# A change to a kernel

A Trainium2 kernel in raw Bass. Each change is traced through the code before it is run; then its result is given, and at the end why.

## The inputs

From the reference program:

~~~python
kernel_name = 'mk_gnn_resnorm_d1_gnn_r8_f7e9a5'
_drawn_inputs = setup_inputs
def setup_inputs(seed: int=0):
    np.random.seed(seed)
    _w = jnp.asarray
    def _rec_inputs():
        import jax
        import jax.numpy as jnp
        _gk = jax.random.key(seed)
        x = -0.000202 + 1 * jax.random.normal(jax.random.fold_in(_gk, 1), (12500, 64), jnp.float32)
        src = jax.random.randint(jax.random.fold_in(_gk, 2), (400000,), 0, 12500, jnp.int32)
        dst = jax.random.randint(jax.random.fold_in(_gk, 3), (400000,), 0, 12500, jnp.int32)
        _o = jnp.argsort(dst, stable=True)
        src = src[_o]
        dst = dst[_o]
        edge_attr_64 = -8.16379e-05 + 0.999858 * jax.random.normal(jax.random.fold_in(_gk, 12), (400000, 64), jnp.float32)
        edge_weight1 = jax.random.uniform(jax.random.fold_in(_gk, 13), (400000, 1), jnp.float32, 0.0, 0.999999)
        return (x, src, dst, edge_attr_64, edge_weight1)
    x, src, dst, edge_attr_64, edge_weight1 = _rec_inputs()
    def _L0_gnn_setup():
        import jax, jax.numpy as jnp
        import numpy as np
        N_SRC = 12500
        N_DST = 12500
        N_EDGES = 200000
        HID = 64
        key = jax.random.key(seed)
        ks = jax.random.split(key, 7)
        feat_src = jax.random.normal(ks[0], (N_SRC, HID), dtype=jnp.float32)
        review_feat = jax.random.normal(ks[1], (N_EDGES, HID), dtype=jnp.float32)
        edge_w = jax.random.uniform(ks[2], (N_EDGES, 1), dtype=jnp.float32)
        bound = float(np.sqrt(6.0 / (HID + HID)))
        node_w = jax.random.uniform(ks[3], (HID, HID), dtype=jnp.float32, minval=-bound, maxval=bound)
        review_w = jax.random.uniform(ks[4], (HID, HID), dtype=jnp.float32, minval=-bound, maxval=bound)
        src_idx = jax.random.randint(ks[5], (N_EDGES,), 0, N_SRC, dtype=jnp.int32)
        dst_idx = jax.random.randint(ks[6], (N_EDGES,), 0, N_DST, dtype=jnp.int32)
        return {'feat_src': feat_src, 'review_feat': review_feat, 'edge_w': edge_w, 'node_w': node_w, 'review_w': review_w, 'src_idx': src_idx, 'dst_idx': dst_idx}
    _L0_gnn_all = _L0_gnn_setup()
    _L0_gnn_in = {k: v for k, v in _L0_gnn_all.items() if k in ('node_w', 'review_w')}
    del _L0_gnn_all
    return {'x': x, 'src': src, 'dst': dst, 'edge_attr_64': edge_attr_64, 'edge_weight1': edge_weight1, 'L0_gnn_node_w': _L0_gnn_in['node_w'], 'L0_gnn_review_w': _L0_gnn_in['review_w']}
def setup_inputs(seed=0):
    import zlib
    import numpy as np
    out = dict(_drawn_inputs(seed))
    spreads = {}
    factors = {}
    for name, (base, spread) in spreads.items():
        noise = np.random.default_rng([zlib.crc32(name.encode()), seed]).standard_normal(out[name].shape)
        drawn = base * np.exp(spread * noise) if base else spread * noise
        out[name] = jnp.asarray(drawn.astype(out[name].dtype))
    for name, factor in factors.items():
        out[name] = (out[name] * factor).astype(out[name].dtype)
    return out
~~~

## The kernel

This version passes the check below.

~~~python
from contextlib import ExitStack
import concourse.bass as bass
from concourse import mybir
ALU = mybir.AluOpType
ACT = mybir.ActivationFunctionType
F32 = mybir.dt.float32
F16 = mybir.dt.float16
BF16 = mybir.dt.bfloat16
I32 = mybir.dt.int32
U32 = mybir.dt.uint32
AX_X = mybir.AxisListType.X
P = 128
LO_BITS = 7
TILES = 25
SLOTS = 4
PARTS = 5
PART_BUFS = 3
WIN = 128
WIN_SHIFT = 7
GT = 18
HOT_BUFS = 3
SPAN = 7
CHUNKS = 88
STEPS = (2, 1, 2, 1, 2)
LAST_STEPS = (2, 2, 2, 2, 2, 2)
LATE_CHUNKS = 2
LN_EPS = 1e-5
def build(nc, x, src, dst, attr, weight, node_w, review_w, out):
    NODES, F = x.shape
    EDGES = src.shape[0]
    CHUNK = P * TILES
    ALL_CHUNKS = EDGES // CHUNK
    GROUP = GT * P
    COUNTED_FROM = CHUNKS * CHUNK
    COUNTED = (EDGES - COUNTED_FROM) // P
    GROUPS = (COUNTED - 1) // GT + 1
    GT0 = COUNTED - (GROUPS - 1) * GT
    PER_PART = TILES // PARTS
    NS = GT * SPAN
    HI = (NODES - 1) // P + 1
    HALF = HI * SPAN // 2
    ROUND_CHUNKS, ROUND_GROUPS = sum(STEPS), len(STEPS)
    ROUNDS = (GROUPS - 1 - len(LAST_STEPS)) // ROUND_GROUPS
    last_chunks = list(range(ROUNDS * ROUND_CHUNKS, CHUNKS - LATE_CHUNKS))
    last_steps = [(g, [last_chunks.pop(0) for _ in range(n)])
                  for g, n in enumerate(LAST_STEPS, ROUNDS * ROUND_GROUPS + 1)]
    assert EDGES == ALL_CHUNKS * CHUNK and 2 * F == P and SLOTS == 4 and ROUND_CHUNKS % SLOTS == 0
    assert last_steps[-1][0] == GROUPS - 1 and len(last_steps) >= 2 and last_chunks
    assert GT0 >= HOT_BUFS and GT % HOT_BUFS == 0
    assert TILES == PARTS * PER_PART and WIN == 1 << WIN_SHIFT and P == 1 << LO_BITS
    assert HI % 2 == 0 and HALF <= 512 and HI * SPAN <= 2048 and NS <= P and ALL_CHUNKS <= P
    MAX_WINDOWS = (NODES - 1) // WIN + 1
    ALL_WINDOWS = MAX_WINDOWS * ALL_CHUNKS
    late_rows = range(((CHUNKS - LATE_CHUNKS) * NODES // ALL_CHUNKS - WIN) // P,
                      (CHUNKS * NODES // ALL_CHUNKS + 2 * WIN) // P + 1)
    LATE_NODES = (late_rows[0] * P, (late_rows[-1] + 1) * P)
    J = 8
    middle = late_rows[len(late_rows) // 2]
    edges = sorted({*range(0, late_rows[0], J), late_rows[0], middle, *range(late_rows[-1] + 1, HI, J), HI})
    blocks = [(h, until - h) for h, until in zip(edges, edges[1:])]
    BLOCKS = len(blocks)
    late = [b for b, (h, _) in enumerate(blocks) if h in late_rows]
    early = [b for b in range(BLOCKS) if b not in late]
    ACT_BLOCKS = len(early) // 2 + 1
    assert late_rows[-1] + 1 < NODES // P and late_rows[0] > 0
    BY_P = NODES // P
    G_DST_DMAS = 1 + (GT - 1) // GT0 + 1
    with ExitStack() as ctx:
        def sb(name, shape, dt=F32):
            return ctx.enter_context(nc.sbuf_tensor(name, shape, dt))
        def ps(name, shape, dt=F32):
            return ctx.enter_context(nc.psum_tensor(name, shape, dt))
        def sem(name):
            return ctx.enter_context(nc.semaphore(name))
        sums = sb("sums", [P, NODES + WIN])
        rows = sb("rows", [P, SLOTS, TILES, 2 * F])
        src_sb = [sb(f"src{s}", [P, TILES], I32) for s in range(SLOTS)]
        dst_sb = [sb(f"dst{s}", [P, TILES], I32) for s in range(SLOTS)]
        w_sb = [sb(f"w{s}", [P, TILES]) for s in range(SLOTS)]
        dst_left = sb("dst_left", [P, TILES])
        scatter = sb("scatter", [P, PART_BUFS, PER_PART, WIN])
        x_tab = sb("x_tab", [P, HI, F])
        counts = sb("counts", [P, HI, NS])
        g_idx = sb("g_idx", [GT, 2, P], I32)
        g_w = sb("g_w", [GT, P])
        g_attr = sb("g_attr", [P, GT, F])
        hi_lo = sb("hi_lo", [GT, 2, P], I32)
        tile_first = sb("tile_first", [GT, 1])
        w_cut = sb("w_cut", [GT, 2, P], BF16)
        KEY, LO, W1, W2, REL, W0 = range(6)
        packed = sb("packed", [GT, W0, P])
        cols = sb("cols", [P, W0 + 1, GT])
        slot_rel = sb("slot_rel", [NS, 1])
        slot_no = sb("slot_no", [NS, 1])
        spread = sb("spread", [GT, NS])
        hot_key = [sb(f"hot_key{b}", [P, HI * SPAN], BF16) for b in range(HOT_BUFS)]
        hot_lo = [sb(f"hot_lo{b}", [P, 3, P], BF16) for b in range(HOT_BUFS)]
        hot_rel = sb("hot_rel", [P, GT, SPAN])
        x_sums = sb("x_sums", [P, NS])
        attr_sums = sb("attr_sums", [P, NS])
        fold = sb("fold", [P, F])
        slot_rows = sb("slot_rows", [NS, 2 * F])
        slot_scatter = sb("slot_scatter", [NS, WIN])
        column = sb("column", [P, WIN])
        count16 = sb("count16", [P, HI * SPAN], F16)
        ident = sb("ident", [P, P])
        eps = sb("eps", [P, 1])
        lo_all = sb("lo_all", [P, ALL_CHUNKS])
        base_tab = sb("base_tab", [1, ALL_CHUNKS], I32)
        window_tab = sb("window_tab", [1, ALL_CHUNKS + 1], I32)
        group_tab = sb("group_tab", [1, GROUPS], I32)
        flag_tab = sb("flag_tab", [1, 2], I32)
        room = counts[:, :, :].rearrange("p h n -> p (h n)")
        def part(at, np_, shape, dt=F32):
            size = 1
            for n in shape:
                size *= n
            flat = room[0:np_, at:at + size]
            flat = flat.bitcast(dt) if dt != F32 else flat
            return at + size, flat.rearrange("p (a b) -> p a b", a=shape[0])
        at, dst_i = part(0, ALL_CHUNKS, [1, CHUNK], I32)
        at, ones = part(at, P, [1, P])
        at, lo_diag = part(at, ALL_CHUNKS, [1, ALL_CHUNKS])
        at, lo_hi_col = part(at, ALL_CHUNKS, [1, 2])
        at, lo_hi_row = part(at, 1, [2, ALL_CHUNKS])
        at, windows_i = part(at, 1, [2, ALL_CHUNKS], I32)
        at, windows_f = part(at, 1, [2, ALL_CHUNKS])
        at, g_dst = part(at, GROUPS, [GT, P], I32)
        at, g_lo_hi = part(at, GROUPS, [2, GT])
        at, g_wide = part(at, GROUPS, [2, GT])
        at, g_bad = part(at, GROUPS, [1, 8])
        at, slot_far = part(at, NS, [2, GT])
        at, g_row = part(at, 1, [1, GROUPS])
        at, g_worst = part(at, 1, [1, 2])
        at, calm = part(at, 1, [4, LATE_CHUNKS])
        assert at <= HI * NS
        w_both = sb("w_both", [F, 2 * F])
        w_t = sb("w_t", [2 * F, 2 * F])
        w_mean = sb("w_mean", [2 * F, 1])
        x_total = sb("x_total", [P, HI])
        size = 2 * J * F
        square = room[:, 0:size].rearrange("p (b j f) -> p b j f", b=2, j=J)
        var, std, rstd = (room[:, size + n * HI:size + (n + 1) * HI] for n in range(3))
        window_ps = ps("window_ps", [P, 512])
        count_ps = [ps(f"count_ps{b}", [P, 2, 512]) for b in range(2)]
        x_sums_ps = ps("x_sums_ps", [P, 512])
        attr_ps = ps("attr_ps", [P, 512])
        turn_ps = ps("turn_ps", [P, 512])
        table_ps, row_ps, w_t_ps = count_ps[0][:, 0, :], count_ps[0][:, 1, :], count_ps[1][:, 1, :]
        out_ps = [count_ps[b][:, :, :].rearrange("p a (j f) -> p (a j) f", f=2 * F) for b in range(2)]
        slot_rows_ps = x_sums_ps[0:NS, P:P + 2 * F]
        slot_window_ps = turn_ps[:, 256:256 + WIN]
        REL_COL = (W0 + 1) * GT
        dst_loaded = sem("dst_loaded")
        g_dst_loaded = sem("g_dst_loaded")
        w_loaded = sem("w_loaded")
        x_tab_loaded = sem("x_tab_loaded")
        pool_made = sem("pool_made")
        consts_ready = sem("consts_ready")
        dve_step = sem("dve_step")
        col_ready = sem("col_ready")
        rows_turned = sem("rows_turned")
        tables_ready = sem("tables_ready")
        w_turned = sem("w_turned")
        w_t_ready = sem("w_t_ready")
        src_landed = [sem(f"src_landed{s}") for s in range(SLOTS)]
        edge_landed = [sem(f"edge_landed{s}") for s in range(SLOTS)]
        gathers_begun = sem("gathers_begun")
        gathered = [[sem(f"gathered{s}_{q}") for q in range(PARTS)] for s in range(SLOTS)]
        slot_free = [sem(f"slot_free{s}") for s in range(SLOTS)]
        scatter_ready = [sem(f"scatter_ready{q}") for q in range(PARTS)]
        part_used = [sem(f"part_used{q}") for q in range(PARTS - PART_BUFS)]
        window_summed = sem("window_summed")
        window_added = sem("window_added")
        left_ready = sem("left_ready")
        g_rows_landed = sem("g_rows_landed")
        g_attr_landed = sem("g_attr_landed")
        prepared = sem("prepared")
        prep_step = sem("prep_step")
        turned = sem("turned")
        cols_ready = sem("cols_ready")
        hot_rel_ready = sem("hot_rel_ready")
        hot_ready = sem("hot_ready")
        counted = sem("counted")
        counts_read = sem("counts_read")
        attr_read = sem("attr_read")
        x_summed = sem("x_summed")
        x_read = sem("x_read")
        slots_turned = sem("slots_turned")
        slots_read = sem("slots_read")
        slots_hot = sem("slots_hot")
        slots_multiplied = sem("slots_multiplied")
        slots_added = sem("slots_added")
        sums_ready = sem("sums_ready")
        out_multiplied = sem("out_multiplied")
        out_added = sem("out_added")
        totals_ready = sem("totals_ready")
        centred = sem("centred")
        squared = sem("squared")
        var_ready = sem("var_ready")
        std_ready = sem("std_ready")
        rstd_ready = sem("rstd_ready")
        act_scaled = sem("act_scaled")
        pool_scaled = sem("pool_scaled")
        stored = sem("stored")
        block = ctx.enter_context(nc.Block())
        def by_partition(dram, c):
            return dram[bass.ds(c * CHUNK, CHUNK)].rearrange("(p k) -> p k", k=TILES)
        def tiles_of(g):
            return GT0 if isinstance(g, int) and g == 0 else GT
        def edges_of(g):
            if isinstance(g, int) and g == 0:
                return bass.ds(COUNTED_FROM, GT0 * P)
            return bass.ds(COUNTED_FROM + GT0 * P + (g - 1) * GROUP, GROUP)
        def tiles_before(g):
            return 0 if isinstance(g, int) and g == 0 else (g - 1) * GT + GT0
        weights = weight.rearrange("e a -> (e a)")
        def is_narrow(eng):
            return eng.value_load(flag_tab[0:1, 0:1], min_val=0, max_val=1)
        def is_calm(eng):
            return eng.value_load(flag_tab[0:1, 1:2], min_val=0, max_val=1)
        def at_slot(c):
            return c, c % SLOTS, c // SLOTS
        def round_steps(r):
            i = 0
            for n, size in enumerate(STEPS):
                chunks = [(r * ROUND_CHUNKS + k, k % SLOTS, r * (ROUND_CHUNKS // SLOTS) + k // SLOTS)
                          for k in range(i, i + size)]
                yield r * ROUND_GROUPS + n + 1, chunks
                i += size
        def each_chunk(eng, first, until, do):
            rounds = range(-(-first // SLOTS), until // SLOTS)
            for c in range(first, rounds[0] * SLOTS):
                do(*at_slot(c))
            with eng.Fori(rounds[0], rounds[-1] + 1) as r:
                for s in range(SLOTS):
                    do(r * SLOTS + s, s, r)
            for c in range((rounds[-1] + 1) * SLOTS, until):
                do(*at_slot(c))
        @block.sync
        def _(sp):
            def load_src(c, s):
                sp.dma_start(src_sb[s][:, :], by_partition(src, c)).then_inc(src_landed[s], 16)
            def load_rest(c, s):
                sp.dma_start(dst_sb[s][:, :], by_partition(dst, c)).then_inc(edge_landed[s], 16)
                sp.dma_start(w_sb[s][:, :], by_partition(weights, c)).then_inc(edge_landed[s], 16)
                sp.dma_start(rows[:, s, :, F:2 * F],
                             attr[bass.ds(c * CHUNK, CHUNK), :].rearrange("(p k) f -> p k f", k=TILES)
                             ).then_inc(edge_landed[s], 16)
            def load_chunk(c, s, r):
                sp.wait_ge(slot_free[s], r + 1)
                load_src(c, s)
                load_rest(c, s)
            for s in range(SLOTS):
                load_src(s, s)
            sp.dma_start(dst_i[:, 0, :], dst.rearrange("(c e) -> c e", e=CHUNK)).then_inc(dst_loaded, 16)
            sp.dma_start(g_dst[1:GROUPS, :, :], dst[COUNTED_FROM + GT0 * P:EDGES].rearrange(
                "(g t e) -> g t e", t=GT, e=P)).then_inc(g_dst_loaded, 16)
            for t0 in range(0, GT, GT0):
                n = min(GT0, GT - t0)
                sp.dma_start(g_dst[0:1, t0:t0 + n, :], dst[COUNTED_FROM:COUNTED_FROM + n * P].rearrange(
                    "(a t e) -> a t e", a=1, e=P)).then_inc(g_dst_loaded, 16)
            sp.dma_start(w_both[:, 0:F], node_w).then_inc(w_loaded, 16)
            sp.dma_start(w_both[:, F:2 * F], review_w).then_inc(w_loaded, 16)
            for s in range(SLOTS):
                load_rest(s, s)
            each_chunk(sp, SLOTS, CHUNKS, load_chunk)
            sp.wait_ge(tables_ready, 1)
            with sp.If(is_narrow(sp) == 0):
                each_chunk(sp, CHUNKS, ALL_CHUNKS, load_chunk)
            for n, b in enumerate(early + late):
                h0, j = blocks[b]
                if n < ACT_BLOCKS:
                    sp.wait_ge(act_scaled, n + 1)
                else:
                    sp.wait_ge(pool_scaled, n - ACT_BLOCKS + 1)
                whole = min(j, BY_P - h0)
                sp.dma_start(out[h0 * P:(h0 + whole) * P, :].rearrange("(h l) f -> l h f", l=P),
                             x_tab[:, h0:h0 + whole, :]).then_inc(stored, 16)
                if whole < j:
                    sp.dma_start(out[BY_P * P:NODES, :], x_tab[0:NODES - BY_P * P, BY_P, :]).then_inc(stored, 16)
            sp.wait_ge(stored, 16 * (BLOCKS + (BY_P < HI)))
        @block.gpsimd
        def _(pool):
            def gather_chunk(c, s, r):
                pool.wait_ge(src_landed[s], (r + 1) * 16)
                pool.wait_ge(slot_free[s], r + 1)
                pool.sem_inc(gathers_begun, 1)
                for k in range(TILES):
                    pool.indirect_dma_start(
                        out=rows[:, s, k, 0:F], out_offset=None, in_=x,
                        in_offset=bass.IndirectOffsetOnAxis(ap=src_sb[s][:, k:k + 1].bitcast(U32), axis=0),
                    ).then_inc(gathered[s][k // PER_PART], 16)
            pool.memset(ident[:, :], 0.0).then_inc(pool_made, 1)
            pool.memset(spread[:, :], 1.0).then_inc(pool_made, 1)
            pool.memset(fold[:, :], 0.0).then_inc(pool_made, 1)
            pool.iota(count16[:, :], pattern=[[1, HI * SPAN]], base=0, channel_multiplier=0,
                      allow_small_or_imprecise_dtypes=True).then_inc(pool_made, 1)
            pool.iota(column[:, :], pattern=[[1, WIN]], base=0, channel_multiplier=0,
                      allow_small_or_imprecise_dtypes=True).then_inc(pool_made, 1)
            pool.iota(slot_far[:, 0, :], pattern=[[-SPAN, GT]], base=0, channel_multiplier=1,
                      allow_small_or_imprecise_dtypes=True).then_inc(pool_made, 1)
            pool.wait_ge(pool_made, 6)
            pool.affine_select(out=ident[:, :], in_=ident[:, :], compare_op=ALU.not_equal, fill=1.0,
                               base=0, pattern=[[-1, P]], channel_multiplier=1).then_inc(pool_made, 1)
            pool.affine_select(out=fold[:, :], in_=fold[:, :], compare_op=ALU.not_equal, fill=1.0,
                               base=0, pattern=[[-1, F]], channel_multiplier=1).then_inc(pool_made, 1)
            pool.affine_select(out=spread[:, :], in_=spread[:, :], compare_op=ALU.is_ge, fill=0.0,
                               base=0, pattern=[[1, NS]], channel_multiplier=-SPAN).then_inc(pool_made, 1)
            pool.wait_ge(pool_made, 9)
            pool.affine_select(out=fold[:, :], in_=fold[:, :], compare_op=ALU.not_equal, fill=1.0,
                               base=-F, pattern=[[-1, F]], channel_multiplier=1).then_inc(pool_made, 1)
            pool.affine_select(out=spread[:, :], in_=spread[:, :], compare_op=ALU.is_ge, fill=0.0,
                               base=SPAN - 1, pattern=[[-1, NS]], channel_multiplier=SPAN).then_inc(pool_made, 1)
            each_chunk(pool, 0, CHUNKS, gather_chunk)
            pool.wait_ge(tables_ready, 1)
            with pool.If(is_narrow(pool) == 0):
                each_chunk(pool, CHUNKS, ALL_CHUNKS, gather_chunk)
            for n, b in enumerate((early + late)[ACT_BLOCKS:]):
                h0, j = blocks[b]
                y = x_tab[:, h0:h0 + j, :]
                pool.wait_ge(rstd_ready, ACT_BLOCKS + n + 1)
                pool.tensor_tensor(y, y, rstd[:, h0:h0 + j].unsqueeze(2).to_broadcast([P, j, F]), ALU.mult
                                   ).then_inc(pool_scaled, 1)
        @block.vector
        def _(dve):
            steps = 0
            def step(ins):
                nonlocal steps
                steps += 1
                ins.then_inc(dve_step, 1)
                dve.wait_ge(dve_step, steps)
            def add_chunk(c, s, r, first=None):
                base = dve.value_load(base_tab[0:1, bass.ds(c, 1)], min_val=0, max_val=NODES - 1)
                if first is None:
                    first = dve.value_load(window_tab[0:1, bass.ds(c, 1)], min_val=0, max_val=ALL_WINDOWS)
                until = dve.value_load(window_tab[0:1, bass.ds(c + 1, 1)], min_val=0, max_val=ALL_WINDOWS)
                dve.wait_ge(edge_landed[s], (r + 1) * 48)
                dve.wait_ge(left_ready, first + c + 1)
                dve.tensor_scalar(dst_left[:, :], dst_sb[s][:, :], lo_all[:, bass.ds(c, 1)], None, ALU.subtract
                                  ).then_inc(left_ready, 1)
                with dve.Fori(first, until) as w:
                    dve.wait_ge(left_ready, w + c + 2)
                    for q in range(PARTS):
                        if q >= PART_BUFS:
                            dve.wait_ge(part_used[q - PART_BUFS], w + 1)
                        for i in range(PER_PART):
                            k = q * PER_PART + i
                            made = dve.tensor_scalar(scatter[:, q % PART_BUFS, i, :], column[:, :],
                                                     dst_left[:, k:k + 1], w_sb[s][:, k:k + 1],
                                                     ALU.is_equal, ALU.mult)
                        made.then_inc(scatter_ready[q], 1)
                    dve.wait_ge(window_summed, w + 1)
                    dve.wait_ge(window_added, w + 1)
                    dve.tensor_scalar(dst_left[:, :], dst_left[:, :], float(WIN), None, ALU.subtract
                                      ).then_inc(left_ready, 1)
                    to = nc.s_assert_within(
                        base + (w - first) * WIN, 0, NODES - 1, skip_runtime_bounds_check_because=
                        "a chunk's last window begins at or before its largest dst, which is a node")
                    dve.tensor_tensor(sums[:, bass.ds(to, WIN)], sums[:, bass.ds(to, WIN)],
                                      window_ps[:, 0:WIN], ALU.add).then_inc(window_added, 1)
                dve.sem_inc(slot_free[s], 1)
                return until
            def prepare(g):
                nt = tiles_of(g)
                dve.wait_ge(g_rows_landed, (g + 1) * 48)
                if not (isinstance(g, int) and g == 0):
                    dve.wait_ge(turned, g)
                src_i, dst_i, w_i = g_idx[0:nt, 0, :], g_idx[0:nt, 1, :], g_w[0:nt, :]
                cut, pack, parts = w_cut[0:nt, :, :], packed[0:nt, :, :], hi_lo[0:nt, :, :]
                dve.tensor_reduce(tile_first[0:nt, :], dst_i, AX_X, ALU.min).then_inc(prep_step, 1)
                dve.tensor_scalar(parts[:, 0, :], src_i, LO_BITS, None, ALU.arith_shift_right)
                dve.tensor_scalar(parts[:, 1, :], src_i, P - 1, None, ALU.bitwise_and)
                dve.tensor_copy(cut[:, 0, :], w_i).then_inc(prep_step, 1)
                dve.wait_ge(prep_step, 5 * g + 2)
                dve.tensor_scalar(pack[:, REL, :], dst_i, tile_first[0:nt, 0:1], None, ALU.subtract)
                dve.tensor_tensor(pack[:, W1, :], w_i, cut[:, 0, :], ALU.subtract).then_inc(prep_step, 1)
                dve.wait_ge(prep_step, 5 * g + 3)
                dve.tensor_copy(cut[:, 1, :], pack[:, W1, :]).then_inc(prep_step, 1)
                dve.scalar_tensor_tensor(pack[:, KEY, :], parts[:, 0, :], float(SPAN), pack[:, REL, :],
                                         ALU.mult, ALU.add)
                dve.tensor_copy(pack[:, LO, :], parts[:, 1, :]).then_inc(prep_step, 1)
                dve.wait_ge(prep_step, 5 * g + 5)
                dve.tensor_tensor(pack[:, W2, :], pack[:, W1, :], cut[:, 1, :], ALU.subtract
                                  ).then_inc(prepared, 1)
            def make_hot(g, tiles):
                n0 = tiles_before(g)
                for t in tiles:
                    h = t % HOT_BUFS
                    if t >= HOT_BUFS:
                        dve.wait_ge(counted, n0 + t - HOT_BUFS + 1)
                    dve.tensor_scalar(hot_key[h][:, :], count16[:, :], cols[:, KEY, t:t + 1], None, ALU.is_equal)
                    for i, part in enumerate((W0, W1, W2)):
                        made = dve.tensor_scalar(hot_lo[h][:, i, :], count16[:, 0:P], cols[:, LO, t:t + 1],
                                                 cols[:, part, t:t + 1], ALU.is_equal, ALU.mult)
                    made.then_inc(hot_ready, 1)
            def begin_hot(g):
                dve.wait_ge(cols_ready, g + 1)
                n0, nt = tiles_before(g), tiles_of(g)
                if not (isinstance(g, int) and g == 0):
                    dve.wait_ge(counted, n0)
                rel = hot_rel[:, 0:nt, :]
                dve.tensor_tensor(rel, column[:, 0:SPAN].unsqueeze(1).to_broadcast([P, nt, SPAN]),
                                  cols[:, REL, 0:nt].unsqueeze(2).to_broadcast([P, nt, SPAN]), ALU.is_equal
                                  ).then_inc(hot_rel_ready, 1)
                dve.wait_ge(hot_rel_ready, g * 2 + 1)
                dve.tensor_tensor(rel, rel, cols[:, W0, 0:nt].unsqueeze(2).to_broadcast([P, nt, SPAN]), ALU.mult
                                  ).then_inc(hot_rel_ready, 1)
                make_hot(g, range(HOT_BUFS))
            def make_slots_hot(g):
                dve.wait_ge(cols_ready, g + 1)
                dve.tensor_scalar(slot_scatter[:, :], column[0:NS, :], slot_rel[:, 0:1], None, ALU.is_equal
                                  ).then_inc(slots_hot, 1)
            def add_slots(g, until):
                base = dve.value_load(group_tab[0:1, bass.ds(g, 1)], min_val=0, max_val=NODES - 1)
                dve.wait_ge(window_added, until + 1)
                dve.wait_ge(slots_multiplied, g + 1)
                dve.tensor_tensor(sums[:, bass.ds(base, WIN)], sums[:, bass.ds(base, WIN)],
                                  slot_window_ps, ALU.add).then_inc(slots_added, 1)
                dve.wait_ge(slots_added, g + 1)
            def total_nodes():
                dve.wait_ge(x_tab_loaded, 32 if NODES % P else 16)
                for h0, j in blocks:
                    made = dve.tensor_reduce(x_total[:, h0:h0 + j], x_tab[:, h0:h0 + j, :], AX_X, ALU.add)
                made.then_inc(totals_ready, 1)
                dve.wait_ge(totals_ready, 1)
            def centre(b):
                h0, j = blocks[b]
                y = x_tab[:, h0:h0 + j, :]
                dve.scalar_tensor_tensor(y, x_total[:, h0:h0 + j].unsqueeze(2).to_broadcast([P, j, F]), -1.0 / F, y,
                                         ALU.mult, ALU.add).then_inc(centred, 1)
            def finish(which, before):
                centre(which[0])
                for n in range(len(which) + 2):
                    if n < len(which):
                        h0, j = blocks[which[n]]
                        y = x_tab[:, h0:h0 + j, :]
                        dve.wait_ge(centred, before + n + 1)
                        dve.wait_ge(out_multiplied, before + n + 1)
                        dve.tensor_tensor(y, y, out_ps[(before + n) % 2][:, 0:j, 0:F], ALU.add).then_inc(out_added, 1)
                    if n + 1 < len(which):
                        centre(which[n + 1])
                    if 1 <= n <= len(which):
                        h0, j = blocks[which[n - 1]]
                        dve.wait_ge(squared, before + n)
                        dve.tensor_reduce(var[:, h0:h0 + j], square[:, (before + n - 1) % 2, 0:j, :], AX_X, ALU.add
                                          ).then_inc(var_ready, 1)
                    if n >= 2:
                        h0, j = blocks[which[n - 2]]
                        dve.wait_ge(std_ready, before + n - 1)
                        dve.reciprocal(rstd[:, h0:h0 + j], std[:, h0:h0 + j]).then_inc(rstd_ready, 1)
            def sums_are_ready(until):
                dve.wait_ge(window_added, until + 1)
                dve.sem_inc(sums_ready, 1)
            for s in range(SLOTS):
                dve.sem_inc(slot_free[s], 1)
            dve.memset(ones, 1.0)
            dve.memset(eps[:, :], LN_EPS)
            dve.memset(x_sums[:, :], 0.0)
            dve.memset(attr_sums[:, :], 0.0)
            dve.memset(slot_rel[:, :], -1.0)
            dve.memset(x_tab[:, HI - 1, :], 0.0).then_inc(consts_ready, 1)
            dve.memset(sums[:, :], 0.0).then_inc(window_added, 1)
            dve.wait_ge(pool_made, 11)
            step(dve.tensor_scalar(slot_far[:, 1, :], slot_far[:, 0, :], 0.0, float(P), ALU.is_lt, ALU.mult))
            step(dve.scalar_tensor_tensor(slot_far[:, 1, :], slot_far[:, 1, :], float(P), slot_far[:, 0, :],
                                          ALU.mult, ALU.add))
            dve.tensor_reduce(slot_no[:, :], slot_far[:, 1, :], AX_X, ALU.min)
            dve.tensor_scalar(spread[0:1, :], spread[0:1, :], 1.0, None, ALU.subtract)
            dve.wait_ge(dst_loaded, 16)
            dve.tensor_reduce(lo_hi_col[:, 0, 1:2], dst_i[:, 0, :], AX_X, ALU.max)
            step(dve.tensor_reduce(lo_hi_col[:, 0, 0:1], dst_i[:, 0, :], AX_X, ALU.min))
            dve.tensor_scalar(lo_diag[:, 0, :], ident[0:ALL_CHUNKS, 0:ALL_CHUNKS], lo_hi_col[:, 0, 0:1], None, ALU.mult)
            dve.wait_ge(g_dst_loaded, G_DST_DMAS * 16)
            dve.tensor_reduce(g_lo_hi[:, 0, :], g_dst, AX_X, ALU.min)
            step(dve.tensor_reduce(g_lo_hi[:, 1, :], g_dst, AX_X, ALU.max))
            dve.tensor_tensor(g_wide[:, 0, :], g_lo_hi[:, 1, :], g_lo_hi[:, 0, :], ALU.subtract)
            step(dve.tensor_scalar(g_wide[:, 1, :], g_lo_hi[:, 0, :], g_lo_hi[:, 0, 0:1], None, ALU.subtract))
            dve.tensor_reduce(g_bad[:, 0, 0:1], g_wide[:, 0, :], AX_X, ALU.max)
            dve.tensor_reduce(g_bad[:, 0, 1:2], g_wide[:, 1, :], AX_X, ALU.max)
            step(dve.tensor_reduce(g_bad[:, 0, 2:3], g_wide[:, 1, :], AX_X, ALU.min))
            dve.tensor_scalar(g_bad[:, 0, 3:4], g_bad[:, 0, 0:1], float(SPAN), None, ALU.is_ge)
            dve.tensor_scalar(g_bad[:, 0, 4:5], g_bad[:, 0, 1:2], float(WIN - SPAN + 1), None, ALU.is_ge)
            step(dve.tensor_scalar(g_bad[:, 0, 5:6], g_bad[:, 0, 2:3], 0.0, None, ALU.is_lt))
            step(dve.tensor_tensor(g_bad[:, 0, 6:7], g_bad[:, 0, 3:4], g_bad[:, 0, 4:5], ALU.add))
            dve.tensor_tensor(g_bad[:, 0, 7:8], g_bad[:, 0, 6:7], g_bad[:, 0, 5:6], ALU.add).then_inc(col_ready, 1)
            dve.wait_ge(rows_turned, 1)
            dve.tensor_copy(lo_hi_row, row_ps[0:1, 0:2 * ALL_CHUNKS].rearrange("p (a c) -> p a c", a=2))
            dve.tensor_copy(g_row[:, 0, :], row_ps[0:1, 256:256 + GROUPS])
            dve.tensor_copy(group_tab[:, :], row_ps[0:1, 320:320 + GROUPS])
            step(dve.tensor_copy(lo_all[:, :], table_ps[:, 0:ALL_CHUNKS]))
            dve.tensor_copy(base_tab[0:1, :], lo_hi_row[:, 0, :])
            step(dve.tensor_tensor(windows_i[:, 0, :], lo_hi_row[:, 1, :], lo_hi_row[:, 0, :], ALU.subtract))
            step(dve.tensor_scalar(windows_i[:, 1, :], windows_i[:, 0, :], WIN_SHIFT, None, ALU.arith_shift_right))
            step(dve.tensor_scalar(windows_f[:, 0, :], windows_i[:, 1, :], 1.0, None, ALU.add))
            step(dve.tensor_tensor_scan(windows_f[:, 1, :], ones[0:1, 0, 0:ALL_CHUNKS], windows_f[:, 0, :], 0.0,
                                        ALU.mult, ALU.add))
            dve.memset(window_tab[:, 0:1], 0)
            dve.tensor_copy(window_tab[:, 1:ALL_CHUNKS + 1], windows_f[:, 1, :])
            dst_of_late = lo_hi_row[:, :, CHUNKS - LATE_CHUNKS:CHUNKS]
            dve.tensor_scalar(calm[:, 0, :], dst_of_late[:, 0, :], float(LATE_NODES[0]), None, ALU.is_ge)
            step(dve.tensor_scalar(calm[:, 1, :], dst_of_late[:, 1, :], float(LATE_NODES[1] - WIN), None, ALU.is_lt))
            step(dve.tensor_tensor(calm[:, 2, :], calm[:, 0, :], calm[:, 1, :], ALU.mult))
            step(dve.tensor_reduce(calm[:, 3, 0:1], calm[:, 2, :], AX_X, ALU.min))
            dve.tensor_copy(flag_tab[:, 1:2], calm[:, 3, 0:1])
            step(dve.tensor_reduce(g_worst[:, 0, 0:1], g_row[:, 0, :], AX_X, ALU.max))
            dve.tensor_scalar(flag_tab[:, 0:1], g_worst[:, 0, 0:1], 0.0, None, ALU.is_equal).then_inc(tables_ready, 1)
            dve.wait_ge(w_turned, 1)
            step(dve.tensor_reduce(w_mean[:, :], w_t_ps[:, 0:F], AX_X, ALU.add))
            step(dve.tensor_scalar(w_mean[:, :], w_mean[:, :], 1.0 / F, None, ALU.mult))
            for a in range(2):
                made = dve.tensor_scalar(w_t[:, a * F:(a + 1) * F], w_t_ps[:, 0:F], w_mean[:, 0:1], None, ALU.subtract)
            made.then_inc(w_t_ready, 1)
            dve.wait_ge(tables_ready, 1)
            dve.sem_inc(left_ready, 1)
            narrow = is_narrow(dve)
            dve.wait_ge(g_rows_landed, 48)
            with dve.If(narrow == 1):
                prepare(0)
                begin_hot(0)
                make_hot(0, range(HOT_BUFS, GT0))
                make_slots_hot(0)
                prepare(1)
                begin_hot(1)
                def step_of(g, chunks):
                    until = add_chunk(*chunks[0])
                    make_hot(g, range(HOT_BUFS, GT))
                    for chunk in chunks[1:]:
                        until = add_chunk(*chunk, until)
                    add_slots(g - 1, until)
                    make_slots_hot(g)
                    if not (isinstance(g, int) and g == GROUPS - 1):
                        prepare(g + 1)
                        begin_hot(g + 1)
                    return until
                with dve.Fori(0, ROUNDS) as r:
                    for g, chunks in round_steps(r):
                        step_of(g, chunks)
                for g, chunks in last_steps:
                    until = step_of(g, [at_slot(c) for c in chunks])
                total_nodes()
                for c in last_chunks:
                    until = add_chunk(*at_slot(c), until)
                add_slots(GROUPS - 1, until)
                dve.wait_ge(x_summed, GROUPS)
                calm_now = is_calm(dve)
                with dve.If(calm_now == 1):
                    sums_are_ready(until)
                    finish(early, 0)
                for c in range(CHUNKS - LATE_CHUNKS, CHUNKS):
                    until = add_chunk(*at_slot(c), until)
                sums_are_ready(until)
                with dve.If(calm_now == 0):
                    dve.sem_inc(sums_ready, 1)
                    finish(early, 0)
            with dve.Else():
                each_chunk(dve, 0, ALL_CHUNKS - 1, add_chunk)
                total_nodes()
                sums_are_ready(add_chunk(*at_slot(ALL_CHUNKS - 1)))
                dve.sem_inc(sums_ready, 1)
                finish(early, 0)
            finish(late, len(early))
        @block.scalar
        def _(act):
            def load_rows(g):
                nt = tiles_of(g)
                for dram, to in ((src, g_idx[0:nt, 0, :]), (dst, g_idx[0:nt, 1, :]), (weights, g_w[0:nt, :])):
                    act.dma_start(to, dram[edges_of(g)].rearrange("(t e) -> t e", e=P)).then_inc(g_rows_landed, 16)
            def load_attr(g):
                act.dma_start(g_attr[:, 0:tiles_of(g), :], attr[edges_of(g), :].rearrange("(t e) f -> e t f", e=P)
                              ).then_inc(g_attr_landed, 16)
            def read_cols(g):
                act.wait_ge(turned, g + 1)
                if not isinstance(g, int) or g >= 1:
                    act.wait_ge(slots_hot, g)
                nt = tiles_of(g)
                act.activation(slot_rel[0:nt * SPAN, :], turn_ps[0:nt * SPAN, REL_COL:REL_COL + 1], ACT.Identity,
                               bias=slot_no[0:nt * SPAN, 0:1])
                act.activation(cols[:, :, 0:nt], turn_ps[:, 0:REL_COL].rearrange("p (q t) -> p q t", t=GT)[:, :, 0:nt],
                               ACT.Copy).then_inc(cols_ready, 1)
            def read_slots(g):
                act.wait_ge(slots_turned, g + 1)
                act.activation(slot_rows[:, :], slot_rows_ps, ACT.Copy).then_inc(slots_read, 1)
            def read_counts(g):
                n0, ns = tiles_before(g), tiles_of(g) * SPAN
                for t in range(tiles_of(g)):
                    act.wait_ge(counted, n0 + t + 1)
                    if t == 0 and not (isinstance(g, int) and g == 0):
                        act.wait_ge(x_summed, g)
                    act.activation(
                        counts[:, :, t * SPAN:(t + 1) * SPAN].rearrange("p (a h) d -> p a h d", a=2),
                        count_ps[t % 2][:, :, 0:HALF].rearrange("p a (h d) -> p a h d", d=SPAN), ACT.Copy
                    ).then_inc(counts_read, 1)
                for odd in range(2):
                    half = slice(odd * F, (odd + 1) * F)
                    tiles = slice(odd, tiles_of(g), 2)
                    last = act.activation(attr_sums[half, :].rearrange("p (t d) -> p t d", d=SPAN)[:, tiles, :],
                                          attr_ps[half, 0:NS].rearrange("p (t d) -> p t d", d=SPAN)[:, tiles, :],
                                          ACT.Copy)
                last.then_inc(attr_read, 1)
            def read_x_sums(g):
                act.wait_ge(x_summed, g + 1)
                ns = tiles_of(g) * SPAN
                act.activation(x_sums[:, 0:ns], x_sums_ps[:, 0:ns], ACT.Copy).then_inc(x_read, 1)
            load_rows(0)
            load_attr(0)
            act.wait_ge(consts_ready, 1)
            act.wait_ge(dst_loaded, 16)
            act.wait_ge(g_dst_loaded, G_DST_DMAS * 16)
            act.dma_start(x_tab[:, 0:BY_P, :], x[0:BY_P * P, :].rearrange("(h l) f -> l h f", l=P)
                          ).then_inc(x_tab_loaded, 16)
            if BY_P < HI:
                act.dma_start(x_tab[0:NODES - BY_P * P, BY_P, :], x[BY_P * P:NODES, :]).then_inc(x_tab_loaded, 16)
            act.wait_ge(tables_ready, 1)
            with act.If(is_narrow(act) == 1):
                read_cols(0)
                load_rows(1)
                read_counts(0)
                load_attr(1)
                read_cols(1)
                load_rows(2)
                read_x_sums(0)
                def step_of(g):
                    read_slots(g - 1)
                    read_counts(g)
                    if not (isinstance(g, int) and g == GROUPS - 1):
                        load_attr(g + 1)
                        read_cols(g + 1)
                        if not (isinstance(g, int) and g == GROUPS - 2):
                            load_rows(g + 2)
                    read_x_sums(g)
                with act.Fori(0, ROUNDS) as r:
                    for g, _ in round_steps(r):
                        step_of(g)
                for g, _ in last_steps:
                    step_of(g)
                read_slots(GROUPS - 1)
            def square_and_root(n):
                h0, j = blocks[(early + late)[n]]
                act.wait_ge(out_added, n + 1)
                if n >= 2:
                    act.wait_ge(var_ready, n - 1)
                act.activation(square[:, n % 2, 0:j, :], x_tab[:, h0:h0 + j, :], ACT.Square).then_inc(squared, 1)
                act.wait_ge(var_ready, n + 1)
                act.activation(std[:, h0:h0 + j], var[:, h0:h0 + j], ACT.Sqrt, bias=eps[:, :], scale=1.0 / F
                               ).then_inc(std_ready, 1)
            for n in range(len(early)):
                square_and_root(n)
            for n in range(ACT_BLOCKS):
                h0, j = blocks[early[n]]
                act.wait_ge(rstd_ready, n + 1)
                for h in range(h0, h0 + j):
                    last = act.activation(x_tab[:, h, :], x_tab[:, h, :], ACT.Copy, scale=rstd[:, h:h + 1])
                last.then_inc(act_scaled, 1)
            for n in range(len(early), BLOCKS):
                square_and_root(n)
        @block.tensor
        def _(pe):
            def sum_chunk(c, s, r, first=None):
                if first is None:
                    first = pe.value_load(window_tab[0:1, bass.ds(c, 1)], min_val=0, max_val=ALL_WINDOWS)
                until = pe.value_load(window_tab[0:1, bass.ds(c + 1, 1)], min_val=0, max_val=ALL_WINDOWS)
                with pe.Fori(first, until) as w:
                    pe.wait_ge(edge_landed[s], (r + 1) * 48)
                    pe.wait_ge(window_added, w + 1)
                    for k in range(TILES):
                        if k % PER_PART == 0:
                            pe.wait_ge(scatter_ready[k // PER_PART], w + 1)
                            pe.wait_ge(gathered[s][k // PER_PART], (r + 1) * (16 * PER_PART))
                        q, i = divmod(k, PER_PART)
                        done = pe.matmul(window_ps[:, 0:WIN], rows[:, s, k, :], scatter[:, q % PART_BUFS, i, :],
                                         start=(k == 0), stop=(k == TILES - 1))
                        if i == PER_PART - 1 and q < PARTS - PART_BUFS:
                            done.then_inc(part_used[q], 1)
                    done.then_inc(window_summed, 1)
                return until
            def turn_cols(g):
                pe.wait_ge(prepared, g + 1)
                if not isinstance(g, int) or g >= 2:
                    pe.wait_ge(slots_added, g - 1)
                if not isinstance(g, int) or g >= 1:
                    pe.wait_ge(cols_ready, g)
                nt = tiles_of(g)
                pe.matmul(turn_ps[0:nt * SPAN, REL_COL:REL_COL + 1], spread[0:nt, 0:nt * SPAN], tile_first[0:nt, 0:1],
                          start=True, stop=True)
                for q in range(W0):
                    pe.transpose(turn_ps[:, q * GT:q * GT + nt], packed[0:nt, q, :], ident[0:nt, 0:nt])
                pe.transpose(turn_ps[:, W0 * GT:W0 * GT + nt], g_w[0:nt, :], ident[0:nt, 0:nt]).then_inc(turned, 1)
            def count_tiles(g):
                pe.wait_ge(g_attr_landed, (g + 1) * 16)
                if not isinstance(g, int) or g >= 1:
                    pe.wait_ge(attr_read, g)
                n0 = tiles_before(g)
                for t in range(tiles_of(g)):
                    h, b = t % HOT_BUFS, t % 2
                    pe.wait_ge(hot_ready, n0 + t + 1)
                    if t % 2 == 0:
                        until = min(t + 2, tiles_of(g))
                        pe.matmul(attr_ps[0:(until - t) * F, t * SPAN:until * SPAN],
                                  g_attr[:, t:until, :].rearrange("p t f -> p (t f)"),
                                  hot_rel[:, t:until, :].rearrange("p t d -> p (t d)"), start=True, stop=True)
                    if not (isinstance(g, int) and n0 + t < 2):
                        pe.wait_ge(counts_read, n0 + t - 1)
                    for i in range(3):
                        for a in range(2):
                            last = pe.matmul(count_ps[b][:, a, 0:HALF], hot_lo[h][:, i, :],
                                             hot_key[h][:, a * HALF:(a + 1) * HALF], start=(i == 0), stop=(i == 2))
                    last.then_inc(counted, 1)
            def sum_x(g):
                ns = tiles_of(g) * SPAN
                pe.wait_ge(counts_read, tiles_before(g) + tiles_of(g))
                if not isinstance(g, int) or g >= 1:
                    pe.wait_ge(slots_read, g)
                for hi in range(HI):
                    if hi == HI // 2 and not (isinstance(g, int) and g == GROUPS - 1):
                        turn_cols(g + 1)
                    half = hi % 2
                    done = pe.matmul(x_sums_ps[half * F:(half + 1) * F, 0:ns], x_tab[:, hi, :], counts[:, hi, 0:ns],
                                     start=(hi < 2), stop=(hi >= HI - 2))
                done.then_inc(x_summed, 1)
            def turn_slots(g):
                pe.wait_ge(x_read, g + 1)
                pe.wait_ge(attr_read, g + 1)
                pe.matmul(slot_rows_ps[:, 0:F], x_sums[:, :], fold[:, :], start=True, stop=True)
                pe.matmul(slot_rows_ps[:, F:2 * F], attr_sums[:, :], fold[:, :], start=True, stop=True
                          ).then_inc(slots_turned, 1)
            def multiply_slots(g):
                pe.wait_ge(slots_read, g + 1)
                pe.wait_ge(slots_hot, g + 1)
                pe.matmul(slot_window_ps, slot_rows[:, :], slot_scatter[:, :], start=True, stop=True
                          ).then_inc(slots_multiplied, 1)
            def multiply_out(which, before, ready):
                pe.wait_ge(sums_ready, ready)
                for n, b in enumerate(which, before):
                    h0, j = blocks[b]
                    if n >= 2:
                        pe.wait_ge(out_added, n - 1)
                    for i in range(j):
                        last = pe.matmul(out_ps[n % 2][:, i, :], sums[:, (h0 + i) * P:(h0 + i + 1) * P], w_t[:, :],
                                         start=True, stop=True)
                    last.then_inc(out_multiplied, 1)
            pe.wait_ge(pool_made, 11)
            pe.wait_ge(col_ready, 1)
            for a in range(2):
                pe.matmul(row_ps[0:1, a * ALL_CHUNKS:(a + 1) * ALL_CHUNKS], lo_hi_col[:, 0, a:a + 1],
                          ident[0:ALL_CHUNKS, 0:ALL_CHUNKS], start=True, stop=True)
            for at_, col in ((256, g_bad[:, 0, 7:8]), (320, g_lo_hi[:, 0, 0:1])):
                pe.matmul(row_ps[0:1, at_:at_ + GROUPS], col, ident[0:GROUPS, 0:GROUPS],
                          start=True, stop=True)
            pe.matmul(table_ps[:, 0:ALL_CHUNKS], ones[0:ALL_CHUNKS, 0, :], lo_diag[:, 0, :],
                      start=True, stop=True).then_inc(rows_turned, 1)
            pe.wait_ge(w_loaded, 32)
            pe.transpose(w_t_ps[:, 0:F], w_both[:, :], ident[0:F, 0:F]).then_inc(w_turned, 1)
            pe.wait_ge(w_t_ready, 1)
            pe.wait_ge(tables_ready, 1)
            with pe.If(is_narrow(pe) == 1):
                turn_cols(0)
                count_tiles(0)
                pe.wait_ge(x_tab_loaded, 32 if NODES % P else 16)
                sum_x(0)
                def step_of(g, chunks):
                    until = sum_chunk(*chunks[0])
                    turn_slots(g - 1)
                    count_tiles(g)
                    for chunk in chunks[1:]:
                        until = sum_chunk(*chunk, until)
                    multiply_slots(g - 1)
                    sum_x(g)
                with pe.Fori(0, ROUNDS) as r:
                    for g, chunks in round_steps(r):
                        step_of(g, chunks)
                for g, chunks in last_steps:
                    step_of(g, [at_slot(c) for c in chunks])
                until = None
                for c in last_chunks:
                    until = sum_chunk(*at_slot(c), until)
                turn_slots(GROUPS - 1)
                multiply_slots(GROUPS - 1)
                calm_now = is_calm(pe)
                with pe.If(calm_now == 1):
                    multiply_out(early, 0, 1)
                for c in range(CHUNKS - LATE_CHUNKS, CHUNKS):
                    until = sum_chunk(*at_slot(c), until)
                with pe.If(calm_now == 0):
                    multiply_out(early, 0, 2)
            with pe.Else():
                pe.wait_ge(x_tab_loaded, 32 if NODES % P else 16)
                pe.wait_ge(g_attr_landed, 16)
                each_chunk(pe, 0, ALL_CHUNKS, sum_chunk)
                multiply_out(early, 0, 2)
            multiply_out(late, len(early), 2)
INPUTS = ["x", "src", "dst", "edge_attr_64", "edge_weight1", "L0_gnn_node_w", "L0_gnn_review_w"]
def kernel(**inputs):
    import numpy as np
    import concourse.bacc as bacc
    from concourse.bass_utils import run_bass_kernel_spmd
    nc = bacc.Bacc("TRN2", target_bir_lowering=False, num_devices=1)
    arrays, args = {}, []
    for name in INPUTS:
        a = np.ascontiguousarray(inputs[name])
        arrays[name] = a
        args.append(nc.dram_tensor(name, a.shape, mybir.dt.from_np(a.dtype), kind="ExternalInput").ap())
    out = nc.dram_tensor("out", arrays["x"].shape, F32, kind="ExternalOutput").ap()
    build(nc, *args, out)
    result = run_bass_kernel_spmd(nc, [arrays], core_ids=[0])
    return result.results[0]["out"]
~~~

## The check

Each version is built for the chip and then run in the instruction-level simulator with its race detector on. The run must end, and the outputs must be finite and agree with the reference within bounds. A version can fail by a data race, a semaphore race, a deadlock, NaN or inf, wrong values, a read of memory that it has not written, or a refusal by the build. The simulator fills memory that was never written with NaN and refuses most reads of bytes that still belong to an earlier tile.

## Change 1, to the kernel above

~~~diff
--- before.py
+++ after.py
@@ -287,6 +287,10 @@
                 pool.wait_ge(slot_free[s], r + 1)
                 pool.sem_inc(gathers_begun, 1)
                 for k in range(TILES):
+                    if k >= 2:
+                        q, i = divmod(k - 2, PER_PART)
+                        pool.wait_ge(gathered[s][q], r * (16 * PER_PART) + 16 * (i + 1))
+                        pool.sem_inc(gathers_begun, 1)
                     pool.indirect_dma_start(
                         out=rows[:, s, k, 0:F], out_offset=None, in_=x,
                         in_offset=bass.IndirectOffsetOnAxis(ap=src_sb[s][:, k:k + 1].bitcast(U32), axis=0),
~~~

### Trace

1. The diff has one hunk, in `gather_chunk` on the Pool queue. For `k >= 2` it adds `pool.wait_ge(gathered[s][q], r * 80 + 16 * (i + 1))` with `q, i = divmod(k - 2, 5)`, then `pool.sem_inc(gathers_begun, 1)`. It touches the semaphores `gathered[s][0..4]` and `gathers_begun`. No buffer, bank or shape changes.

2. Does the code build? `PER_PART` is 25 / 5 = 5, and `q` runs 0..4 because k - 2 runs 0..22, so q ends at 4 with i = 2. Each index lies in the 4 x 5 list. `r` is either an int from `at_slot` or the `Fori` variable, and `pool.wait_ge(src_landed[s], (r + 1) * 16)` already waits on an expression in `r`. No new operand touches memory. The names `q` and `i` are local and collide with nothing later in the function. This closes.

3. Is `gathers_begun` disturbed? The printed code declares it and increments it on Pool only, and no line waits on it. Its count per chunk rises from 1 to 24. For 88 chunks that is 2112, a count that nothing reads. This closes.

4. Can Pool deadlock? At k = 2 it waits for 16 on `gathered[s][0]`; gathers 0 and 1 have been issued and owe 32 in all. At k = 6, the wait is q = 0, i = 4, value 80; gathers 0 to 4 owe exactly 80. At k = 24, k - 2 = 22 gives q = 4, i = 2, value 48; gathers 20 to 23 owe 64. Every target is owed by gathers already issued, and those gathers depend on no later Pool instruction. No cycle arises with PE, which waits for `(r + 1) * 80`, or with `slot_free`, which is waited on at the chunk's start. This closes.

5. Do the bases hold over rounds? Round r adds 5 gathers x 16 = 80 to each `gathered[s][q]`, so the start of round r is r * 80. Reuse of slot s needs `slot_free[s] >= r + 1`. DVE raises that after its window loop, in which `window_summed` follows matmuls that waited for the full 80s. So no increment of the previous round is outstanding when round r starts, given at least one window per chunk; `windows_f` adds 1.0 to a shifted max minus min, which gives at least one. The base closes.

6. Which increments can meet the wait at k = 2? The gathers for k = 0 and k = 1 both carry `.then_inc(gathered[s][k // PER_PART], 16)` with k // 5 = 0, so both raise `gathered[s][0]`. Nothing waits between them, since the new branch needs k >= 2. When Pool waits for r * 80 + 16, both are in flight and owe 32 to that one semaphore.

7. Does anything order their completions? The Trainium skill's page on DMA bandwidth and descriptors says that a semaphore's 16 is made of up to sixteen separate engine increments, that two DMAs in flight on one semaphore can fill each other's count, and that DMAs on one queue are not ordered in completion. So the threshold 16 can be met by gather 0, by gather 1, or by a mix of their engine increments. The wait does not identify gather k - 2.

8. Middle trips: k = 3 waits for 32 with gathers 1 and 2 possibly outstanding, the same shape. At k = 6 the target is 80, the whole total of part 0, and gather 5 is on part 1, so this one is unambiguous. At k = 7 the target is 16 on part 1 with gathers 5 and 6 both owing to it, ambiguous again. At k = 24 the target 48 on part 4 stands with gathers 20 to 23 issued, ambiguous also.

9. Did any passing wait have this form? `edge_landed[s]` is awaited at 48, the whole of three DMAs. `stored` is awaited at its total. `g_rows_landed` is awaited at multiples of 48, with the next load issued after `turned`, which follows `prepare`. PE awaits `gathered` at full 80s. All are totals of what is in flight; the new waits are the first partial ones.

10. Is data harmed? Gathers write disjoint `rows[:, s, k, 0:F]`, and PE still awaits 80, so values and memory order are unchanged. No data race, NaN or wrong value follows.

11. Ranking: the single fault is the partial wait on a semaphore that two unordered gathers raise, met at the first chunk at k = 2. A detector of semaphore races should report it there. The remaining doubt is whether it treats one Pool queue's completions as ordered, in which case the version would pass.

Verdict before the run: it fails with a semaphore race (chance of passing: 20 in 100).

### Result

The version failed with a semaphore race.

~~~text
SemaphoreRace: Pool (I-308) waits for semaphore $121 gathered0_0 >= 16, which can be met by Pool (I-299) (incremented it to 16) and also by Pool (I-302) (incremented it to 32): on hardware the wait may pass after either.
~~~

## Trying a fix

Step 6 found this fault: I-299 and I-302 are the gathers for k = 0 and k = 1, both raising `gathered0_0`, and I-308 is the wait at k = 2. The two gathers in flight need different semaphores, so `k % PARTS` must choose, with PE's targets to match.

~~~diff
--- before.py
+++ after.py
@@ -289,5 +289,5 @@
                 for k in range(TILES):
                     if k >= 2:
-                        q, i = divmod(k - 2, PER_PART)
+                        i, q = divmod(k - 2, PARTS)
                         pool.wait_ge(gathered[s][q], r * (16 * PER_PART) + 16 * (i + 1))
                         pool.sem_inc(gathers_begun, 1)
@@ -295,5 +295,5 @@
                         out=rows[:, s, k, 0:F], out_offset=None, in_=x,
                         in_offset=bass.IndirectOffsetOnAxis(ap=src_sb[s][:, k:k + 1].bitcast(U32), axis=0),
-                    ).then_inc(gathered[s][k // PER_PART], 16)
+                    ).then_inc(gathered[s][k % PARTS], 16)
             pool.memset(ident[:, :], 0.0).then_inc(pool_made, 1)
             pool.memset(spread[:, :], 1.0).then_inc(pool_made, 1)
@@ -671,5 +671,5 @@
                         if k % PER_PART == 0:
                             pe.wait_ge(scatter_ready[k // PER_PART], w + 1)
-                            pe.wait_ge(gathered[s][k // PER_PART], (r + 1) * (16 * PER_PART))
+                        pe.wait_ge(gathered[s][k % PARTS], r * (16 * PER_PART) + 16 * (k // PARTS + 1))
                         q, i = divmod(k, PER_PART)
                         done = pe.matmul(window_ps[:, 0:WIN], rows[:, s, k, :], scatter[:, q % PART_BUFS, i, :],
~~~

Gathers k - 2 and k - 1 now raise different semaphores, and gather k + 5 is issued only after Pool has waited for gather k. PE's waits become partial, but every uncounted increment follows the counted ones through Pool's waits. Each semaphore still gains 80 per chunk, so the round bases hold. The risks are the detector's view of PE's partial targets and the 25 waits per window. Chance of passing: 87 in 100.

The patched version passed the check.

The run confirms the cure: with each wait answerable by one gather only, the check passes. It does not show that all three edits were needed, and the patched version was not run on a chip. By the code PE's targets did not have to change, though this was not run: gather `20 + q`, the last on semaphore `q`, is issued only after Pool has waited for gather `18 + q`, and all five semaphores stand at their totals before tile 20, so PE's old waits would still cover every tile. The lag of two gathers is kept; the price is 25 waits in PE's tile loop instead of 5. "PE's waits become partial" holds for `k` below 20 only: from there the targets are `r * 80 + 80`.

## Why change 1 failed

A count proves one gather done only if no other unordered gather can fill it; the message refuses a wait that either of two gathers can meet, and the Trainium skill's DMA page supports that. Before, `gathered` was awaited only at PE's whole-part totals.

On a chip the added wait could pass early, but it only paces issue: PE still waits for 80 before reading `rows`, and no printed line waits on `gathers_begun`. By the code, only the checker objects; not run on a chip.

The trace in hindsight. The forecast of the trace was right. Steps 6 and 7 decided it, and both hold. Recounted: 24 increments of `gathers_begun` per chunk, 2112 for 88 chunks; targets 16, 32, 80, 16 and 48 at `k` = 2, 3, 6, 7 and 24. All agree with the code. The failing run settles the doubt left in step 11: the detector does not treat completions of gathers on one Pool queue as ordered. The patched version shows that partial targets pass when Pool's own waits order the later increments on each semaphore.

To carry over. When a change adds a wait to pace DMAs that share a semaphore, list every DMA that can raise it: the target proves the counted ones done only if each increment it does not count is ordered after the wait or after the counted increments. Otherwise the check reports a semaphore race even where no data depends on that wait.
